# A change to a kernel

A Trainium2 kernel in raw Bass. Each change is traced through the code before it is run; then its result is given, and at the end why.

## The inputs

From the reference program:

~~~python
kernel_name = 'mk_gnn_resnorm_d4_gnn_r8_b9cd20'
~~~

The reference program's inputs, by name, type and shape:

~~~text
x: float32 [6250, 96]
src: int32 [106250]
dst: int32 [106250]
edge_attr_4: float32 [106250, 4]
edge_weight: float32 [106250]
L0_gnn_W1: float32 [96, 96]
L0_gnn_b1: float32 [96]
L0_gnn_W2: float32 [96, 96]
L0_gnn_b2: float32 [96]
L1_gnn_Wl1: float32 [96, 96]
L1_gnn_bl1: float32 [96]
L1_gnn_Wr1: float32 [96, 96]
L1_gnn_Wl2: float32 [96, 96]
L1_gnn_bl2: float32 [96]
L1_gnn_Wr2: float32 [96, 96]
L2_gnn_mlp_w: float32 [96, 192]
L2_gnn_mlp_b: float32 [96]
L3_gnn_W_node: float32 [96, 96]
L3_gnn_b_node: float32 [96]
L3_gnn_g_node: float32 [96]
L3_gnn_beta_node: float32 [96]
L3_gnn_W_edge: float32 [4, 96]
L3_gnn_b_edge: float32 [96]
L3_gnn_g_edge: float32 [96]
L3_gnn_beta_edge: float32 [96]
L3_gnn_W_msg: float32 [288, 96]
L3_gnn_b_msg: float32 [96]
L3_gnn_g_msg: float32 [96]
L3_gnn_beta_msg: float32 [96]
~~~

## The kernel

This version passes the check below. Parts that the changes do not touch are left out, as marked.

~~~python
import concourse.bass as bass
from concourse import mybir
from contextlib import ExitStack
def build(nc, x, pairs, weight_rows, edges, tails, mats_dram, rows_dram, bias_rows, cols, w_edge, out, N, E, F, FE):
    mats = list(mats_dram)
    fp32, bf16, fp16, i32 = mybir.dt.float32, mybir.dt.bfloat16, mybir.dt.float16, mybir.dt.int32
    ALU, ACT, AX = mybir.AluOpType, mybir.ActivationFunctionType, mybir.AxisListType
    P, U = 128, 8
    GE = P * U
    NG = -(-E // GE)
    NG += -NG % 4
    NT = NG * U
    FT, RT = E // P, E % P
    NPAD_E = NG * GE - E
    NB = -(-N // P)
    CB = 7
    assert NB % CB == 0 and F % 32 == 0 and F < P and RT
    NCH = NB // CB
# ... lines 19 to 47 left out
    with ctx:
# ... lines 49 to 52 left out
        def sem(name):
            return ctx.enter_context(nc.semaphore(name))
# ... lines 55 to 73 left out
        TAB = sb("TAB", [P, NB, F])
# ... lines 75 to 86 left out
        bias_bc = sb("bias_bc", [P, F])
# ... lines 88 to 182 left out
        def in_tab(n):
            fourth[0] += n
            assert fourth[0] <= NB * F
            return TAB[:, :, :].rearrange("p b f -> p (b f)")[:, fourth[0] - n:fourth[0]]
# ... lines 187 to 208 left out
        ps45 = pb("ps45", [P, 8, P])
# ... lines 210 to 221 left out
        class Chain:
            def __init__(self, eng, semaphore, base, length):
                self.eng, self.sem, self.base, self.length, self.n = eng, semaphore, base, length, 0
            def __call__(self, ins):
                self.n += 1
                ins.then_inc(self.sem, 1)
                self.eng.wait_ge(self.sem, self.base + self.n)
            def done(self):
                assert self.n == self.length, (self.n, self.length)
# ... lines 231 to 234 left out
        tabf = TAB[:, :, :].rearrange("p b f -> p (b f)")
# ... lines 236 to 263 left out
        windows_ps = [(ps01, ps67[:, 0:4, :]), (ps45, ps67[:, 4:8, :])]
# ... lines 265 to 281 left out
        with nc.Block() as block:
            @block.vector
            def _(eng):
                N_DVE = 92
                link = Chain(eng, s_dve, 0, N_DVE)
                def less(n, out, full):
                    eng.wait_ge(s_act, n + 1)
                    link(nc.vector.tensor_tensor(out, full, ea_part[n], ALU.subtract))
                    eng.sem_inc(s_less, 1)
                def edge_weights(link):
# ... lines 292 to 294 left out
                    link(nc.vector.tensor_tensor(wm, wf, w6[:, :, :], ALU.subtract))
                    link(nc.vector.tensor_scalar(wpart, w6[:, :, :], rowsel[:, 0:1], None, ALU.mult))
                    link(nc.vector.tensor_copy(w6[:, :, :], wm))
                    link(nc.vector.tensor_tensor(wf, wm, w6[:, :, :], ALU.subtract))
# ... lines 299 to 325 left out
                link(nc.vector.tensor_copy(spread_in[0:NG, 0, :], tmin[0:NG, :].to_broadcast([NG, P])))
                link(nc.vector.tensor_copy(spread_in[0:NG, 1, :], tmax[0:NG, :].to_broadcast([NG, P])))
# ... lines 328 to 340 left out
                link(nc.vector.tensor_tensor(by_group, by_group, gathB.unsqueeze(2).to_broadcast([P, NGATH, U]), ALU.subtract))
# ... lines 342 to 344 left out
                link(nc.vector.tensor_tensor(dstrel[:, :, :], dstrel[:, :, :], grpB.unsqueeze(2).to_broadcast([P, NG, U]), ALU.subtract))
                link(nc.vector.tensor_copy(base_row[0:1, :], grpB[0:1, :]))
                link(nc.vector.tensor_scalar(group_base[0:1, :], grpB[0:1, :], float(NP), None, ALU.min))
                link(nc.vector.tensor_tensor(base_run[0:1, :], ps23[0:1, 4, 0:NG], base_row[0:1, :], ALU.subtract))
# ... lines 349 to 363 left out
                def to_bound(h):
                    return bound[0:NVT, h * HV:(h + 1) * HV].unsqueeze(2).to_broadcast([NVT, HV, P])
# ... lines 366 to 380 left out
                for h in range(2):
                    eng.wait_ge(s_fetch[h], 32 * HV)
                    link(nc.vector.tensor_copy(by_window(run_a, h), run_of(1, h)))
                    link(nc.vector.tensor_tensor(by_window(run_b, h), by_window(run_a, h), to_bound(h), ALU.subtract))
# ... lines 385 to 405 left out
                wlink = Chain(eng, s_dve, N_DVE, 5)
# ... lines 407 to 413 left out
            def _(eng):
# ... lines 415 to 434 left out
                for sel, lo, hi in ((0, 0, 3 * CU), (1, 3 * CU, 5 * CU), (2, 5 * CU, 6 * CU)):
                    eng.affine_select(out=rowsel[:, sel:sel + 1], in_=rowsel[:, sel:sel + 1], compare_op=ALU.is_ge, fill=0.0,
                                      base=-lo, pattern=[[0, 1]], channel_multiplier=1).then_inc(s_sel, 1)
                    eng.wait_ge(s_sel, 2 * sel + 1)
                    eng.affine_select(out=rowsel[:, sel:sel + 1], in_=rowsel[:, sel:sel + 1], compare_op=ALU.is_ge, fill=0.0,
                                      base=hi - 1, pattern=[[0, 1]], channel_multiplier=-1).then_inc(s_sel, 1)
                    eng.wait_ge(s_sel, 2 * sel + 2)
                def fetch_runs(h, after):
                    eng.wait_ge(s_dve, after)
                    eng.sem_inc(loop_gate, 1)
# ... lines 445 to 454 left out
            def _(eng):
                eng.dma_start(first_i, edges["dst"][0:1, :].to_broadcast([P, FT])).then_inc(s_first, 16)
# ... lines 457 to 489 left out
            def _(eng):
# ... lines 491 to 499 left out
                nc.tensor.matmul(flat(ps45[:, 0:4, :])[:, 0:5 * F], ones_row[0:1, :], brow[0:1, 0:5, :].rearrange("a b f -> a (b f)"),
# ... lines 501 to 517 left out
            def _(eng):
# ... lines 519 to 526 left out
                for part, source, after in ((0, ea_all, 0), (1, ea_rest, 1), (2, ea_rest, 2)):
                    if after:
                        eng.wait_ge(s_less, after)
                    nc.scalar.activation(ea_part[part], source, ACT.Copy).then_inc(s_act, 1)
                eng.wait_ge(s_pe, 3)
                nc.scalar.activation(flat(bias_all[:, :, :]), flat(ps45[:, 0:4, :])[:, 0:5 * F], ACT.Copy).then_inc(s_bias, 1)
# ... lines 533 to 537 left out
        def one_hot(eng, dest, g, offsets):
            return nc.vector.tensor_tensor(dest, offsets[:, :].unsqueeze(1).to_broadcast([P, U, P]),
                                           dstrel[:, bass.ds(g, 1), :].rearrange("p a u -> p (a u)").unsqueeze(2).to_broadcast([P, U, P]),
# ... lines 541 to 546 left out
        def start_phase(link, target):
# ... lines 548 to 550 left out
            link.eng.sem_inc(loop_gate, 1)
# ... lines 552 to 609 left out
        row_ps = [ps01, ps23, ps45]
        degT_ps = ps45[:, 4, 0:NB]
        apply_ps = [flat(ps45[:, 0:4, :])[:, 0:3 * F], flat(ps45[:, 4:8, :])[:, 0:3 * F]]
# ... lines 613 to 615 left out
        def bc(ap):
            return ap.unsqueeze(2).to_broadcast([P, CB, F])
        def rows_of(r):
            return X if r in (3, 5) else TAB
# ... lines 620 to 627 left out
        with nc.Block() as block:
# ... lines 629 to 683 left out
            def _(eng):
# ... lines 685 to 688 left out
                def rem(n):
# ... lines 690 to 694 left out
                    nc.gpsimd.tensor_tensor(rem3[n % 2], rows_of(r)[:, b, :], Hs[:, b, 0:F], ALU.subtract).then_inc(rem_up, 1)
                def low(n):
# ... lines 697 to 699 left out
                    nc.gpsimd.tensor_tensor(Hs[:, b, 2 * F:3 * F], rem3[n % 2], Hs[:, b, F:2 * F], ALU.subtract).then_inc(parts_up, 1)
# ... lines 701 to 714 left out
                def stray_rows(r):
                    with eng.Fori(0, S) as i:
# ... lines 717 to 720 left out
                        eng.sem_inc(loop_gate, 1)
# ... lines 722 to 740 left out
                eng.sem_inc(loop_gate, 1)
# ... lines 742 to 746 left out
            def _(eng):
                def count_row(c):
                    eng.wait_ge(counted, c + 1)
                    nc.scalar.activation(aggX[:, c * CW:(c + 1) * CW].rearrange("p (h n) -> p h n", h=2),
                                         row_ps[c % 3][0:F + 1, :, :].rearrange("p (h b) n -> p h (b n)", h=2)[:, :, 0:CW // 2],
                                         ACT.Copy).then_inc(deg_rows, 1)
                def evacuate(q):
# ... lines 754 to 759 left out
                    if 4 * j + 4 <= VW:
                        nc.scalar.activation(blk[g % 3][:, :, 4 * j * WN:(4 * j + 4) * WN].rearrange("p b (h d) -> p h b d", h=2), two,
                                             ACT.Copy).then_inc(evac, 1)
                    else:
                        nc.scalar.activation(blk[g % 3][:, :, 4 * j * WN:P], two[:, 0, :, 0:P - 4 * j * WN], ACT.Copy).then_inc(evac, 1)
                def hi(n):
# ... lines 766 to 773 left out
                    nc.scalar.activation(Hs[:, b, 0:F], rows_of(n // NCH + 1)[:, b, :], ACT.Copy).then_inc(hi_up, 1)
                def mid(n):
# ... lines 776 to 778 left out
                    nc.scalar.activation(Hs[:, b, F:2 * F], rem3[n % 2], ACT.Copy).then_inc(mid_up, 1)
                def turn(n):
                    c = n % NCH
                    eng.wait_ge(turn_up, n + 1)
                    nc.scalar.activation(aggT[:, c * CW:(c + 1) * CW], flat(turn_ps[0:F, 0:CB, :]), ACT.Copy).then_inc(turned, 1)
                def node_T(r, c):
# ... lines 785 to 787 left out
                    nc.scalar.activation(xT[0:F, :], flat(ps01[0:F, 0:CB, :]), ACT.Copy).then_inc(rb_x, 1)
# ... lines 789 to 806 left out
                for c in range(NCH):
                    hi(c)
                    if c == 0:
                        eng.wait_ge(deg_out, 16)
                    else:
                        mid(c - 1)
# ... lines 813 to 816 left out
                mid(NCH - 1)
                for q in range(2 * NCH, NBLK * EV):
                    evacuate(q)
                for r in range(1, ROUNDS):
# ... lines 821 to 823 left out
                    if r == 1:
                        for c in range(NCH):
                            hi(r * NCH + c)
                            if c:
                                mid(r * NCH + c - 1)
                                turn(r * NCH + c - 1)
                        mid(r * NCH + NCH - 1)
# ... lines 831 to 837 left out
                    if r in PAIRED:
                        hi(r * NCH)
                        hi(r * NCH + 1)
                        mid(r * NCH)
                        hi(r * NCH + 2)
                        mid(r * NCH + 1)
# ... lines 844 to 846 left out
                    if r in PAIRED:
                        for c in range(2, NEARLY - 1):
                            hi(r * NCH + c + 1)
                            mid(r * NCH + c)
                        mid(r * NCH + NEARLY - 1)
# ... lines 852 to 855 left out
                    if r in PAIRED:
                        for c in range(NEARLY, NCH):
                            hi(r * NCH + c)
                            mid(r * NCH + c)
            @block.vector
            def _(eng):
                S = strays(eng)
                eng.sem_inc(l_acc, 1)
                def keys(t):
                    if t % 4 == 0:
                        if t >= 12:
                            eng.wait_ge(built, t - 8)
                        nc.vector.tensor_tensor(srchot[(t // 4) % 3], iota_key[:, 0:P].unsqueeze(1).to_broadcast([P, 4, P]),
                                                slo_w[:, t:t + 4].unsqueeze(2).to_broadcast([P, 4, P]), ALU.is_equal)
# ... lines 870 to 872 left out
                def window_hots(piece):
                    a, b = (0, HALF) if piece == 0 else (HALF, NV * NVT)
                    nc.vector.tensor_tensor(hot[:, a * WN:b * WN].rearrange("p (v d) -> p v d", d=WN),
                                            iota0[:, 0:WN].unsqueeze(1).to_broadcast([P, b - a, WN]),
                                            relT[:, a:b].unsqueeze(2).to_broadcast([P, b - a, WN]), ALU.is_equal).then_inc(hot_up, 1)
                def gather_hots(r, k):
# ... lines 879 to 881 left out
                    nc.vector.tensor_tensor(gathot[kk % 2][:, :, :], iota_key[:, 0:P].unsqueeze(1).to_broadcast([P, U, P]),
                                            grel[:, k, :].unsqueeze(2).to_broadcast([P, U, P]), ALU.is_equal).then_inc(gathot_up, 1)
# ... lines 884 to 899 left out
                def stray_sums(r, n_next):
                    link = Chain(eng, l_link, 3 * r + S * (4 * r), 3)
# ... lines 902 to 905 left out
                    eng.sem_inc(loop_gate, 1)
                    with eng.Fori(0, S) as i:
                        n, t = i + S * r, i % NT
                        link = Chain(eng, l_link, (i + S * r) * 4 + (3 * r + 3), 4)
                        eng.sem_inc(loop_gate, 1)
# ... lines 911 to 927 left out
                klink = Chain(eng, kw_link, 0, 5)
# ... lines 929 to 936 left out
                dlink = Chain(eng, deg_up, 1, 4)
# ... lines 938 to 941 left out
                for c in range(NCH):
                    b = slice(c * CB, (c + 1) * CB)
                    nc.vector.tensor_tensor(TAB[:, b, :], X[:, b, :], bc(dinv[:, b]), ALU.mult).then_inc(rows_up, 1)
# ... lines 945 to 950 left out
                def first(r, c):
# ... lines 952 to 954 left out
                    link = Chain(eng, e_link, sum(NCH * base[i] for i in range(1, r)) + c * base[r], base[r])
# ... lines 956 to 959 left out
                    if r == 1:
                        nc.vector.scalar_tensor_tensor(out=TAB[:, b, :], in0=got_ps, scalar=0.0, in1=bc(dinv2[:, b]),
                                                       op0=ALU.max, op1=ALU.mult).then_inc(rows_up, 1)
                        eng.wait_ge(rows_up, NCH + c + 1)
                        eng.sem_inc(prod_read, 1)
# ... lines 965 to 972 left out
                    if r == 3:
                        nc.vector.tensor_scalar(TAB[:, b, :], t, 0.0, None, ALU.max).then_inc(rows_up, 1)
                    elif r != 1:
                        link(nc.vector.tensor_reduce(s1[c % 2], t, AX.X, ALU.add))
                        link(nc.vector.tensor_scalar(s1[c % 2], s1[c % 2], -1.0 / F, None, ALU.mult))
                        eng.sem_inc(centre, 1)
# ... lines 979 to 981 left out
                def second_half(r, c):
# ... lines 983 to 985 left out
                    link = Chain(eng, inv_link, 2 * n, 2)
# ... lines 987 to 989 left out
                def low(n):
# ... lines 991 to 993 left out
                    nc.vector.tensor_tensor(Hs[:, b, 2 * F:3 * F], rem3[n % 2], Hs[:, b, F:2 * F], ALU.subtract).then_inc(parts_up, 1)
                def last_rem(n):
# ... lines 996 to 999 left out
                    nc.vector.tensor_tensor(rem3[n % 2], rows_of(r)[:, b, :], Hs[:, b, 0:F], ALU.subtract).then_inc(rem_up, 1)
                def node_sums(r, c):
# ... lines 1002 to 1004 left out
                    add = bias_all[:, r - 1, :].unsqueeze(1).to_broadcast([P, CB, F])
# ... lines 1006 to 1088 left out
            def _(eng):
# ... lines 1090 to 1125 left out
                def turn(n):
# ... lines 1127 to 1130 left out
                    for j in range(CB):
                        last = nc.tensor.transpose(turn_ps[0:F, j, :], TAB[:, c * CB + j, :], ident[:, :])
# ... lines 1133 to 1140 left out
                def node_T(r, c):
                    n = (r - 3) * NCH + c
                    node = X if r == 3 else TAB
# ... lines 1144 to 1310 left out
        p_T, p_xT, p_pmm, p_p, p_tab = sem("p_T"), sem("p_xT"), sem("p_pmm"), sem("p_p"), sem("p_tab")
# ... lines 1312 to 1316 left out
        er_banks = ps45
# ... lines 1318 to 1362 left out
        def stddev(eng, tt3, s1, v1, root):
# ... lines 1364 to 1368 left out
            eng.sem_inc(loop_gate, 1)
# ... lines 1370 to 1377 left out
        with nc.Block() as block:
            @block.gpsimd
            def _(eng):
                S = strays(eng)
                with eng.Fori(0, S) as i:
# ... lines 1383 to 1386 left out
                    eng.sem_inc(loop_gate, 1)
# ... lines 1388 to 1390 left out
                for k in range(NWG):
# ... lines 1392 to 1395 left out
                    eng.sem_inc(loop_gate, 1)
# ... lines 1397 to 1401 left out
            def _(eng):
# ... lines 1403 to 1409 left out
                for c in range(NCH):
                    eng.wait_ge(p_p, c + 1)
                    eng.dma_start(table[c * CW:(c + 1) * CW, :].rearrange("(b p) f -> p b f", p=P), TAB[:, c * CB:(c + 1) * CB, :]).then_inc(p_tab, 16)
                eng.wait_ge(p_tab, 16 * NCH)
            @block.scalar
            def _(eng):
                def new_rows(c):
# ... lines 1417 to 1419 left out
                    nc.scalar.activation(newT[c % 2][0:F, :], flat(ps45[0:F, 0:CB, :]), ACT.Copy).then_inc(p_xT, 1)
                def source_operands(c):
                    eng.wait_ge(p_pmm, c + 1)
                    nc.scalar.activation(TAB[:, c * CB:(c + 1) * CB, :], ps67[:, 0:CB, 0:F], ACT.Copy).then_inc(p_p, 1)
                def turned_rows(i):
# ... lines 1425 to 1428 left out
                    nc.scalar.activation(node_xT[i % 2][0:F, 0:wide], node_T_ps[:, 0:wide], ACT.Copy).then_inc(nd_xT, 1)
                def evacuate(u):
# ... lines 1431 to 1435 left out
                    nc.scalar.activation(wadj[:, :, at:at + wide], build_ps[u % 3][:, :, 0:wide], ACT.Copy).then_inc(evac, 1)
# ... lines 1437 to 1461 left out
            def _(eng):
                S = strays(eng)
                eng.wait_ge(s_back, 96)
                link = Chain(eng, k_link, 0, 13)
# ... lines 1466 to 1496 left out
                def stray_sums():
                    eng.sem_inc(loop_gate, 1)
                    with eng.Fori(0, S) as i:
                        n, t = i + S * ROUNDS, i % NT
                        link = Chain(eng, l_link, i * 5 + S * (4 * ROUNDS) + 3 * ROUNDS, 5)
                        eng.sem_inc(loop_gate, 1)
# ... lines 1503 to 1561 left out
                def first(c):
                    link = Chain(eng, nd_link, max(4 * c - 1, 0), 3)
# ... lines 1564 to 1570 left out
                    eng.sem_inc(nd_read, 1)
                    ln_first(link, t, s1r[c % 2])
                    eng.sem_inc(nd_var, 1)
                    link.done()
                def second(c):
                    link = Chain(eng, nd_link, min(4 * c + 6, 4 * NCH - 1), 1)
# ... lines 1577 to 1585 left out
            def _(eng):
# ... lines 1587 to 1602 left out
                def stray_products():
                    eng.sem_inc(loop_gate, 1)
# ... lines 1605 to 1670 left out
                def turn_result(c):
# ... lines 1672 to 1674 left out
                    for j in range(CB):
                        last = nc.tensor.transpose(ps45[0:F, j, :], X[:, c * CB + j, :], ident[:, :])
# ... lines 1677 to 1691 left out
                    source_product(c)
        bn = sb("bn", [F, 40])
        bn_sd, bn_pe, bn_link = sem("bn_sd"), sem("bn_pe"), sem("bn_link")
        BN_LINKS = 9
        def bcol(i):
            return bn[:, i:i + 1]
        def batchnorm(eng, link, total, square, count, gamma, beta, at, var_up, sd_up, n):
            mean, var, tmp, scale, shift = bcol(at + 2), bcol(at + 3), bcol(at + 4), bcol(at), bcol(at + 1)
            link(nc.vector.tensor_scalar(mean, total, 1.0 / count, None, ALU.mult))
            link(nc.vector.tensor_scalar(var, square, 1.0 / count, None, ALU.mult))
            link(nc.vector.tensor_tensor(tmp, mean, mean, ALU.mult))
            link(nc.vector.tensor_tensor(var, var, tmp, ALU.subtract))
            link(nc.vector.tensor_scalar(var, var, 0.0, None, ALU.max))
            eng.sem_inc(var_up, 1)
            eng.wait_ge(sd_up, n + 1)
            link(nc.vector.reciprocal(var, var))
            link(nc.vector.tensor_tensor(scale, var, cvec(gamma), ALU.mult))
            link(nc.vector.tensor_tensor(tmp, mean, scale, ALU.mult))
            link(nc.vector.tensor_tensor(shift, cvec(beta), tmp, ALU.subtract))
        def batch_stddev(eng, at, var_up, sd_up, n):
            eng.wait_ge(var_up, n + 1)
            nc.scalar.activation(bcol(at + 3), bcol(at + 3), ACT.Sqrt, bias=eps_col[0:F, 0:1]).then_inc(sd_up, 1)
        bn_var = sem("bn_var")
        def edge_constants(engine, eng):
            if engine == "scalar":
                batch_stddev(eng, 0, bn_var, bn_sd, 0)
            if engine == "tensor":
                eng.wait_ge(bn_link, BN_LINKS + 4)
                nc.tensor.matmul(ps23[0:1, 0, 0:F], bcol(1), mat("Wfeat"), start=True, stop=True).then_inc(bn_pe, 1)
            if engine == "vector":
                link = Chain(eng, bn_link, 0, EDGE_LINKS)
                link(nc.vector.tensor_scalar(bcol(6), cvec("b_edge"), 0.0, None, ALU.max))
                link(nc.vector.tensor_tensor(bcol(7), bcol(6), bcol(6), ALU.mult))
                link(nc.vector.scalar_tensor_tensor(out=est[:, 0:1], in0=bcol(6), scalar=-float(NPAD_E), in1=est[:, 0:1],
                                                    op0=ALU.mult, op1=ALU.add))
                link(nc.vector.scalar_tensor_tensor(out=est[:, 1:2], in0=bcol(7), scalar=-float(NPAD_E), in1=est[:, 1:2],
                                                    op0=ALU.mult, op1=ALU.add))
                batchnorm(eng, link, est[:, 0:1], est[:, 1:2], E, "g_edge", "beta_edge", 0, bn_var, bn_sd, 0)
                eng.wait_ge(bn_pe, 1)
                link(nc.vector.tensor_tensor(crow[0:1, :], ps23[0:1, 0, 0:F], bias("b_msg"), ALU.add))
                link(nc.vector.tensor_scalar(mat("Wfeat"), mat("Wfeat"), bcol(0), None, ALU.mult))
                link.done()
# ... lines 1734 to 1744 stand in the diff
        MSG0 = NG + 24
        names = "oh ohb ohT ohTs er ers pre hs relu msq".split()
        q = {name: sem(f"q_{name}") for name in names}
        q_win = [sem("q_win0"), sem("q_win1")]
        q_pass, f_stat, f_deg = sem("q_pass"), sem("f_stat"), sem("f_deg")
        tabf = TAB[:, :, :].rearrange("p b f -> p (b f)")
        UF = U * F
        hsum = big3[:, 0:UF]
        OUT, HOTS, SUMS = WIN, WIN + 1, WIN + 1 + F
        US = U * SUMS
        operand = [o.rearrange("p (u n) -> p u n", n=SUMS) for o in (
            oh_room[:, 0:US], work_all[:, CB * P:CB * P + US], tabf[:, 0:US], tabf[:, US:2 * US])]
        assert US <= 2 * GE and US <= 2 * CB * P
        oh32 = [o[:, :, 0:HOTS] for o in operand]
        h32 = [o[:, :, HOTS:SUMS] for o in operand]
        UB = U * (HOTS + 1)
        ohb = [tabf[:, 2 * US:2 * US + UB].bitcast(bf16)[:, r * UB:(r + 1) * UB].rearrange("p (u n) -> p u n", n=HOTS + 1)[:, :, 0:HOTS] for r in range(2)]
        ohT_sb = big2[:, 0:GE // 2].bitcast(bf16).rearrange("p (u e) -> p u e", e=P)
        rows_zero, neg_in = sem("rows_zero"), sem("neg_in")
        ohT_ps = ps45[0:HOTS, 0:4, :].rearrange("p b n -> p (b n)").bitcast(bf16).rearrange("p (u e) -> p u e", e=P)
        NODE_SQ, NODE_BN, NODE_MM, NODE_TILES = 4, 12, 14, 3
        NADD = -(-NB // NODE_TILES)
        NODE_AT = {NODE_MM + 2 * i: i for i in range(NADD)}
        assert NODE_SQ + NCH < NODE_BN and max(NODE_AT) + 1 < NG
        nb_var, nb_sd, nb_link, nf_add = sem("nb_var"), sem("nb_sd"), sem("nb_link"), sem("nf_add")
        NB_LINKS = BN_LINKS + 5
        sq_scratch = tabf[0:F, 2 * US + UB:2 * US + UB + CW]
        assert 2 * US + UB + CW <= NB * F
        node_cols, nodes_scale = work[3][0:F, 2 * F:3 * F + 1], work[3][0:F + 1, F:2 * F]
        gram = big2[0:F, GE // 2:GE // 2 + F]
        gram_diag = big2[0:F, GE // 2 + 3 * F:GE // 2 + 4 * F]
        negative = big2[0:1, GE // 2 + F:GE // 2 + F + 3 * F // 2].bitcast(bf16)
        NODE_PS = SUMS + SUMS % 2
        assert NODE_PS + NODE_TILES * F <= 4 * P
        node_ps = [t[:, NODE_PS:NODE_PS + NODE_TILES * F].rearrange("p (b f) -> p b f", f=F) for t in (ps6, ps7)]
        first_pass = bcol(38)
        with nc.Block() as block:
            @block.gpsimd
            def _(eng):
                K = passes(eng)
                with eng.Fori(0, K) as k:
                    for g in range(NG):
                        eng.wait_ge(q["hs"], k * NG + max(g - NROW + 3, 2))
                        if g == NROW - 1:
                            eng.wait_ge(q_pass, k + 1)
                        eng.sem_inc(loop_gate, 1)
                        for u in range(U):
                            eng.indirect_dma_start(
                                out=rows[g % NROW][:, u, :], out_offset=None, in_=table[:, :],
                                in_offset=bass.IndirectOffsetOnAxis(ap=idx_all[:, g, u:u + 1], axis=0)).then_inc(gathered[g % NROW], 16)
            @block.sync
            def _(eng):
                K = passes(eng)
                eng.wait_ge(p_split, 1)
                for r in range(2):
                    eng.dma_start(qtable[NP + r * (P // 2):NP + (r + 1) * (P // 2), :], qpad[r * (P // 2):(r + 1) * (P // 2), :]).then_inc(m_q[r], 16)
                for c in range(NCH):
                    eng.wait_ge(p_split, c + 2)
                    eng.dma_start(qtable[c * CW:(c + 1) * CW, :].rearrange("(b p) f -> p b f", p=P), qst3[c % 2]).then_inc(m_q[c % 2], 16)
                for r in range(2):
                    eng.wait_ge(m_q[r], Q_STORED[r])
                eng.dma_start(aggX[F:F + 1, 0:NP], degrow.rearrange("(a b) p -> a (b p)", a=1)).then_inc(f_deg, 16)
                eng.wait_ge(f_deg, 16)
                eng.wait_ge(rows_zero, 7)
                for r in range(2):
                    eng.dma_start(qwin[r][OUT:OUT + 1, :], negative).then_inc(neg_in, 16)
                eng.wait_ge(neg_in, 32)
                with eng.Fori(0, K) as k:
                    eng.wait_ge(q_pass, k + 1)
                    eng.sem_inc(loop_gate, 1)
                    for g in range(NG):
                        at = eng.value_load(basek_i[0:1, g:g + 1], min_val=0, max_val=NP)
                        eng.wait_ge(q["pre"], k * NG + g + 1)
                        eng.dma_start(qwin[g % 2][0:WIN, :], qtable[bass.ds(at, WIN), :]).then_inc(q_win[g % 2], 16)
                        if g % EGC == EGC - 1:
                            c = g // EGC
                            eng.wait_ge(q["er"], k * NG + g + 3)
                            eng.dma_start(ea_chunk[c % 2][0:KE, :, :, :].rearrange("p g h e -> p (g h e)"), eaT_dram[(c + 2) % ECH, :, :]).then_inc(m_ea[c % 2], 16)
                    for i in range(2):
                        eng.wait_ge(m_ea[i], k * (ECH // 2 * 16) + (ECH // 2 + 1) * 16)
                        eng.sem_inc(loop_gate, 1)
# ... lines 1826 to 1832 stand in the diff
                        eng.wait_ge(p_mm, c - 1)
                    nc.scalar.activation(nodesT[c % 2][0:F, :], flat(psA[c % 2][0:F, 0:CB, :]), ACT.Copy).then_inc(p_xT, 1)
                def node_features(c):
                    eng.wait_ge(p_mm, c + 1)
                    w = min(CW, N - c * CW) - 4 * P
                    if w < CW - 4 * P:
                        nc.scalar.activation(rT[:, c * CW + 4 * P + w:(c + 1) * CW], ps7[0:F, w:CW - 4 * P], ACT.Relu, bias=cvec("b_node"))
                    nc.scalar.activation(rT[:, c * CW:c * CW + 4 * P], ps6[0:F, :], ACT.Relu, bias=cvec("b_node"),
# ... lines 1841 to 1851 stand in the diff
                with eng.Fori(0, K) as k:
                    def wait(name, g):
                        eng.wait_ge(q[name], k * NG + g + 3)
                    def features(g, r):
                        wait("er", g)
                        wait("pre", g - 1)
                        nc.scalar.activation(big[0:F, :], flat(ps01[0:F, :, :]), ACT.Relu, bias=cvec("b_edge")).then_inc(q["ers"], 1)
                    def messages(g, r):
                        wait("hs", g)
                        eng.wait_ge(summed, k * NG + MSG0 + g + 1)
                        nc.scalar.activation(h32[g % 4], hsum.rearrange("p (u f) -> p u f", f=F), ACT.Relu).then_inc(q["relu"], 1)
                    def narrow_hots(g, s):
                        wait("oh", g)
                        wait("ohT", g - 2)
                        nc.scalar.activation(ohb[s % 2], oh32[s], ACT.Copy).then_inc(q["ohb"], 1)
                    for g in range(2):
                        narrow_hots(g, g)
                        features(g, g)
                    def ones_below(c):
                        nc.scalar.activation(spare[F:F + 1, c * CW:(c + 1) * CW], one_col[F:F + 1, 0:1].to_broadcast([1, CW]), ACT.Copy)
                    def node_squares(c):
                        w = min(CW, N - c * CW)
                        eng.wait_ge(f_stat, k * NCH + c + 1)
                        nc.scalar.activation(sq_scratch[:, 0:w], rT[:, c * CW:c * CW + w], ACT.Square, accum_out=bcol(16 + c)).then_inc(f_stat, 1)
                    for g in range(NG):
                        messages(g, g % 2)
                        if g + 2 < NG:
                            narrow_hots(g + 2, (g + 2) % 4)
                            features(g + 2, g % 2)
                        if NODE_SQ <= g < NODE_SQ + NCH:
                            ones_below(g - NODE_SQ)
                            node_squares(g - NODE_SQ)
                        if g == NODE_BN:
                            batch_stddev(eng, 8, nb_var, nb_sd, k)
            @block.vector
            def _(eng):
                K = passes(eng)
                for name in names:
                    eng.sem_inc(q[name], 2)
# ... lines 1891 to 1920 stand in the diff
                link(nc.vector.tensor_copy(base_run[0:1, :], base_row[0:1, :]))
                link(nc.vector.memset(msq[:, :], 0.0))
                link(nc.vector.memset(gram, 0.0))
                link(nc.vector.memset(first_pass, 1.0))
                link.done()
                eng.wait_ge(p_mm, NCH)
                for r in range(2):
                    eng.wait_ge(m_q[r], Q_STORED[r])
                nc.vector.memset(big[F:P, :], 0.0).then_inc(rows_zero, 1)
                eng.wait_ge(rows_zero, 8)
                with eng.Fori(0, K) as k:
                    link = Chain(eng, k_link, k * 6 + 18, 6)
                    start_pass(link)
                    vlink = Chain(eng, v_link, k * 3, 3)
                    vlink(nc.vector.tensor_scalar(flat(w_all[:, :, :]), flat(dstrel[:, :, :]), iotak[:, 0:1], 0.0, ALU.subtract, ALU.is_lt))
                    vlink(nc.vector.tensor_scalar(work[0][:, 0:NG * U], flat(dstrel[:, :, :]), iotak[:, 0:1], float(WIN), ALU.subtract, ALU.is_ge))
                    vlink(nc.vector.tensor_tensor(flat(w_all[:, :, :]), flat(w_all[:, :, :]), work[0][:, 0:NG * U], ALU.max))
                    vlink.done()
                    eng.sem_inc(q_pass, 1)
                    def wait(name, g):
                        eng.wait_ge(q[name], k * NG + g + 3)
                    def hots(g, s, free=False):
                        if not free:
                            eng.wait_ge(summed, k * NG + MSG0 + (g + 1))
                        nc.vector.tensor_copy(oh32[s][:, :, OUT], w_all[:, g, :])
                        for u in range(U):
                            last = nc.vector.tensor_scalar(oh32[s][:, u, 0:WIN], iotak[:, 0:WIN], dstrel[:, g, u:u + 1],
                                                           None, ALU.is_equal)
                        last.then_inc(q["oh"], 1)
                    def transposed(g, r):
                        wait("ohT", g)
                        wait("pre", g - 1)
                        nc.vector.tensor_copy(flat(ohT_sb[0:HOTS, :, :]), flat(ohT_ps)).then_inc(q["ohTs"], 1)
                    def add_rows(g):
                        wait("pre", g)
                        wait("relu", g - 1)
                        eng.wait_ge(gathered[g % NROW], k * M_GATHERED[g % NROW] + (W_GATHERED[g % NROW] + (g // NROW + 1) * (16 * U)))
                        nc.vector.tensor_tensor(hsum.rearrange("p (u f) -> p u f", f=F), ps23[:, :, 0:F], rows[g % NROW][:, :, :], ALU.add).then_inc(q["hs"], 1)
                    def accumulate_sums(g, r):
                        add = accumulate(eng, aggT, g, (ps6, ps7)[r][0:F, 0:WIN])
                        eng.wait_ge(summed, k * NG + MSG0 + g + 5)
                        eng.wait_ge(acc_done, k * NG + MSG0 + g + 2)
# ... lines 1963 to 1965 left out
                    def node_norm():
                        nlink = Chain(eng, nb_link, k * NB_LINKS, NB_LINKS)
                        nlink(nc.vector.tensor_reduce(bcol(15), bn[:, 24:24 + 2 * NCH], AX.X, ALU.add))
                        eng.wait_ge(f_stat, k * NCH + NCH + 1)
                        nlink(nc.vector.tensor_reduce(bcol(23), bn[:, 16:16 + NCH], AX.X, ALU.add))
                        batchnorm(eng, nlink, bcol(15), bcol(23), N, "g_node", "beta_node", 8, nb_var, nb_sd, k)
                        nlink(nc.vector.tensor_scalar(node_cols[:, 0:F], ident[0:F, 0:F], bcol(8), first_pass, ALU.mult, ALU.mult))
                        nlink(nc.vector.tensor_scalar(node_cols[:, F:F + 1], bcol(9), first_pass, None, ALU.mult))
                        return nlink
                    def node_add(i):
                        tiles = slice(i * NODE_TILES, min(NB, (i + 1) * NODE_TILES))
                        nc.vector.tensor_tensor(X[:, tiles, :], X[:, tiles, :], node_ps[(NODE_MM + 2 * i) % 2][:, 0:tiles.stop - tiles.start, :], ALU.add).then_inc(nf_add, 1)
                    def step(g, nlink):
                        r = g % 2
                        add_rows(g)
                        if g + 2 < NG:
                            hots(g + 2, (g + 2) % 4, free=g < 2)
                        if g:
                            accumulate_sums(g - 1, 1 - r)
                        if g - 1 in NODE_AT:
                            node_add(NODE_AT[g - 1])
                        if g + 2 < NG:
                            transposed(g + 2, r)
                        if g == NODE_BN:
                            return node_norm()
                        if g == NODE_BN + 2:
                            nlink(nc.vector.tensor_copy(nodes_scale, node_ps[(NODE_BN + 1) % 2][0:F + 1, 0, :]))
                            nlink.done()
                    hots(0, 0, free=True)
                    hots(1, 1, free=True)
                    transposed(0, 0)
                    transposed(1, 1)
                    nlink = None
                    for g in range(NG):
                        nlink = step(g, nlink) or nlink
                    accumulate_sums(NG - 1, 1)
                    eng.wait_ge(acc_done, k * NG + MSG0 + (NG + 2))
                    wait("msq", NG - 1)
                    end_pass(link)
                    link(nc.vector.memset(first_pass, 0.0))
                    link(nc.vector.tensor_tensor(gram_diag, gram, ident[0:F, 0:F], ALU.mult))
                    link(nc.vector.tensor_reduce(msq[:, :], gram_diag, AX.X, ALU.add))
                    link.done()
            @block.tensor
# ... lines 2010 to 2016 stand in the diff
                    for j in range(CB):
                        last = nc.tensor.transpose(psA[c % 2][0:F, j, :], X[:, c * CB + j, :], ident[:, :])
                    last.then_inc(p_T, 1)
                def products(c):
                    eng.wait_ge(p_xT, NCH + c + 1)
                    eng.wait_ge(p_q, c + 1)
                    for j in range(CB):
                        last = nc.tensor.matmul(ps45[:, j, 0:F], nodesT[c % 2][0:F, j * P:(j + 1) * P], mat("Wdst"), start=True, stop=True)
                    last.then_inc(p_qmm, 1)
                    if c:
                        eng.wait_ge(p_r, c)
                    nc.tensor.matmul(ps6[0:F, :], mat("Wnode"), nodesT[c % 2][0:F, 0:4 * P], start=True, stop=True)
                    nc.tensor.matmul(ps7[0:F, 0:CW - 4 * P], mat("Wnode"), nodesT[c % 2][0:F, 4 * P:CW], start=True, stop=True).then_inc(p_mm, 1)
                eng.wait_ge(bn_link, EDGE_LINKS)
                nc.tensor.matmul(ps45[:, 0, 0:F], ones_row[0:1, :], crow[0:1, :], start=True, stop=True).then_inc(bn_pe, 1)
                turn_nodes(0)
                for c in range(NCH):
                    if c + 1 < NCH:
                        turn_nodes(c + 1)
                    products(c)
                eng.wait_ge(p_xT, 2 * NCH)
                eng.wait_ge(p_r, NCH)
                eng.wait_ge(p_q, NCH + 1)
                eng.wait_ge(rows_zero, 8)
                with eng.Fori(0, K) as k:
                    def wait(name, g):
                        eng.wait_ge(q[name], k * NG + g + 3)
                    def operands(g, s):
                        r = s % 2
                        wait("ohb", g)
                        wait("ohTs", g - 1)
                        for u in range(U):
                            last = nc.tensor.transpose(ohT_ps[:, u, :], ohb[r][:, u, :], identb[:, :])
                        last.then_inc(q["ohT"], 1)
                        c, e = divmod(g, EGC)
                        if e == 0:
                            eng.wait_ge(m_ea[c % 2], k * (ECH // 2 * 16) + (c // 2 + 1) * 16)
                        wait("ers", g - 1)
                        for u in range(U):
                            last = nc.tensor.matmul(ps01[0:F, u, :], w6_all[:, u % UH, :], ea_chunk[c % 2][:, e, u // UH, :], start=True, stop=True)
                        last.then_inc(q["er"], 1)
                    def preact(g, r, half):
                        wait("ers", g)
                        wait("ohTs", g)
                        wait("hs", g - 1)
                        eng.wait_ge(q_win[r], (k * (NG // 2) + half) * 16 + 16)
                        for u in range(U):
                            nc.tensor.matmul(ps23[:, u, 0:F], big[:, u * P:(u + 1) * P], M[:, mats.index("Wfeat"), :], start=True, stop=False)
                            for part in range(3):
                                last = nc.tensor.matmul(ps23[:, u, 0:F], ohT_sb[:, u, :], qwin[r][:, part * F:(part + 1) * F],
                                                        start=False, stop=part == 2)
                        last.then_inc(q["pre"], 1)
                    def node_result(i):
                        if i == 0:
                            eng.wait_ge(nb_link, k * NB_LINKS + NB_LINKS)
                        for j, b in enumerate(range(i * NODE_TILES, min(NB, (i + 1) * NODE_TILES))):
                            last = nc.tensor.matmul(node_ps[(NODE_MM + 2 * i) % 2][:, j, :], spare[0:F + 1, b * P:(b + 1) * P], nodes_scale, start=True, stop=True)
                        return last
                    def sums(g, s):
                        r = s % 2
# ... lines 2077 to 2109 left out
        with nc.Block() as block:
# ... lines 2111 to 2117 left out
            def _(eng):
                link = Chain(eng, bn_link, EDGE_LINKS, FINAL_LINKS)
# ... lines 2120 to 2125 left out
                eng.sem_inc(f_d, 1)
                eng.wait_ge(bn_pe, 3)
                link(nc.vector.tensor_copy(sums_scale, ps6[0:F + 1, 0:F]))
                link.done()
                eng.sem_inc(f_d, 1)
                def first(c):
                    link = Chain(eng, f_link, c * FIRST + max(c - 1, 0) * LAST, FIRST)
# ... lines 2133 to 2136 left out
                    eng.sem_inc(f_read, 1)
                    ln_first(link, ttf[c % 2], s1r[c % 2])
                    eng.sem_inc(nd_var, 1)
                    link.done()
                def second(c):
                    r = c % 2
                    link = Chain(eng, f_link, min(c + 2, NCH) * FIRST + c * LAST, LAST)
# ... lines 2144 to 2153 left out
            def _(eng):
                eng.wait_ge(f_d, 1)
                nc.tensor.transpose(ps6[0:F + 1, 0:F], scale_cols, ident[0:F, 0:F]).then_inc(bn_pe, 1)
# ... lines 2157 to 2183 left out
    N, F = a["x"].shape
# ... lines 2185 to 2202 left out
    P = 128
# ... lines 2204 to 2223 left out
~~~

## The check

Each version is built for the chip and then run in the instruction-level simulator with its race detector on. The run must end, and the outputs must be finite and agree with the reference within bounds. A version can fail by a data race, a semaphore race, a deadlock, NaN or inf, wrong values, a read of memory that it has not written, or a refusal by the build. The simulator fills memory that was never written with NaN and refuses most reads of bytes that still belong to an earlier tile. The race detector takes semaphore waits and drains, with what follows from them, as order. Queue order serves between TensorE's matmuls and transposes, except in the row-tile case below; on another engine it does not order a compute instruction's write after an earlier compute instruction's read, whatever the distance. It also counts as data races, when nothing orders them, two engines on one PSUM bank and 32-partition quadrant, reads included; two matmuls from different row tiles of one tiling mode into one bank and quadrant; and two Pool instructions in which different Q7 cores both read or both write the same 16 partitions, the cores being counted from each operand's start partition. A wait on an engine's compute instruction covers its earlier compute instructions. Most reads of SBUF or PSUM bytes last written under another tensor's name are refused, padding included.

## Change 1, to the kernel above

~~~diff
--- before.py
+++ after.py
@@ -1734,11 +1734,11 @@
         EDGE_LINKS = BN_LINKS + 6
         qparts = [t[:, :].bitcast(bf16)[:, 0:CB * 3 * F].rearrange("p (b t f) -> p b t f", t=3, f=F) for t in (big, big3)]
         qst3 = [t[:, :].bitcast(bf16)[:, 0:CB * 3 * F].rearrange("p (b c) -> p b c", c=3 * F) for t in (big, big3)]
-        qf = TAB[:, 0:CB, :]
+        qf = [TAB[:, i * CB:(i + 1) * CB, :] for i in range(2)]
         qpad = oh_room.bitcast(bf16)[:, 0:3 * F]
         nodesT = [work[2], work[3]]
         p_mm, p_q, p_r = sem("p_mm"), sem("p_q"), sem("p_r")
-        p_link, p_split, p_qmm = sem("p_link"), sem("p_split"), sem("p_qmm")
+        p_link, p_split, p_qmm, p_hi = sem("p_link"), sem("p_split"), sem("p_qmm"), sem("p_hi")
         m_q = [sem("m_q0"), sem("m_q1")]
         Q_STORED = [16 * (NCH - NCH // 2) + 16, 16 * (NCH // 2) + 16]
         v_link = sem("v_link")
@@ -1826,7 +1826,6 @@
             @block.scalar
             def _(eng):
                 K = passes(eng)
-                edge_constants("scalar", eng)
                 def node_rows(c):
                     eng.wait_ge(p_T, NCH + c + 1)
                     if c >= 2:
@@ -1841,11 +1840,17 @@
                                          accum_out=bcol(24 + 2 * c))
                     nc.scalar.activation(rT[:, c * CW + 4 * P:c * CW + 4 * P + w], ps7[0:F, 0:w], ACT.Relu, bias=cvec("b_node"),
                                          accum_out=bcol(25 + 2 * c)).then_inc(p_r, 1)
+                def target_high(c):
+                    eng.wait_ge(p_q, c + 2)
+                    eng.wait_ge(m_q[c % 2], c // 2 * 16 + 16)
+                    nc.scalar.activation(qparts[c % 2][:, :, 0, :], qf[c % 2], ACT.Copy).then_inc(p_hi, 1)
+                edge_constants("scalar", eng)
+                node_rows(0)
                 for c in range(NCH):
-                    node_rows(c)
-                    if c:
-                        node_features(c - 1)
-                node_features(NCH - 1)
+                    if c + 1 < NCH:
+                        node_rows(c + 1)
+                    target_high(c)
+                    node_features(c)
                 eng.wait_ge(p_r, NCH)
                 eng.wait_ge(m_q[0], Q_STORED[0])
                 eng.sem_inc(loop_gate, 1)
@@ -1891,30 +1896,32 @@
                 eng.sem_inc(acc_done, MSG0 - NWG + 2)
                 eng.sem_inc(f_stat, 1)
                 nc.vector.memset(qpad, 0.0).then_inc(p_split, 1)
+                edge_constants("vector", eng)
+                eng.wait_ge(bn_pe, 2)
+                nc.vector.tensor_copy(bias_bc[:, :], ps45[:, 0, 0:F]).then_inc(p_q, 1)
+                eng.wait_ge(p_q, 1)
                 for c in range(2):
                     nc.vector.memset(ea_chunk[c][KE:P, :, :, :].rearrange("p g h e -> p (g h e)"), 0.0).then_inc(rows_zero, 1)
                     nc.vector.memset(qwin[c], 0.0).then_inc(rows_zero, 1)
                 nc.vector.memset(flat(ohT_sb), 0.0).then_inc(rows_zero, 1)
                 nc.vector.memset(negative[:, F:3 * F], 0.0).then_inc(rows_zero, 1)
                 nc.vector.memset(negative[:, 0:F], -1e30).then_inc(rows_zero, 1)
-                edge_constants("vector", eng)
-                eng.wait_ge(bn_pe, 2)
-                nc.vector.tensor_copy(bias_bc[:, :], ps45[:, 0, 0:F]).then_inc(p_q, 1)
-                eng.wait_ge(p_q, 1)
+                def with_bias(c):
+                    eng.wait_ge(p_qmm, c + 1)
+                    nc.vector.tensor_tensor(qf[c % 2], ps45[:, 0:CB, 0:F], bias_bc[:, :].unsqueeze(1).to_broadcast([P, CB, F]), ALU.add).then_inc(p_q, 1)
                 def target_operands(c):
                     hi, mid, lo = (qparts[c % 2][:, :, part, :] for part in range(3))
-                    link = Chain(eng, p_link, c * 4, 4)
-                    eng.wait_ge(p_qmm, c + 1)
-                    link(nc.vector.tensor_tensor(qf, ps45[:, 0:CB, 0:F], bias_bc[:, :].unsqueeze(1).to_broadcast([P, CB, F]), ALU.add))
-                    eng.sem_inc(p_q, 1)
-                    eng.wait_ge(m_q[c % 2], c // 2 * 16 + 16)
-                    link(nc.vector.tensor_copy(hi, qf))
-                    link(nc.vector.tensor_tensor(qf, qf, hi, ALU.subtract))
-                    link(nc.vector.tensor_copy(mid, qf))
+                    link = Chain(eng, p_link, c * 2, 2)
+                    eng.wait_ge(p_hi, c + 1)
+                    link(nc.vector.tensor_tensor(qf[c % 2], qf[c % 2], hi, ALU.subtract))
+                    link(nc.vector.tensor_copy(mid, qf[c % 2]))
                     link.done()
-                    nc.vector.tensor_tensor(lo, qf, mid, ALU.subtract).then_inc(p_split, 1)
+                    nc.vector.tensor_tensor(lo, qf[c % 2], mid, ALU.subtract).then_inc(p_split, 1)
                     eng.wait_ge(p_split, c + 2)
+                with_bias(0)
                 for c in range(NCH):
+                    if c + 1 < NCH:
+                        with_bias(c + 1)
                     target_operands(c)
                 link = Chain(eng, k_link, 13, 5)
                 link(nc.vector.tensor_copy(iotak[:, :], iota0[:, :]))
@@ -2010,7 +2017,6 @@
             def _(eng):
                 K = passes(eng)
                 eng.sem_inc(summed, MSG0 - NWG + 4)
-                edge_constants("tensor", eng)
                 def turn_nodes(c):
                     if c >= 2:
                         eng.wait_ge(p_xT, NCH + c - 1)
~~~

### Trace

1. The diff, in order.
 - Constants: `qf` becomes a list of two views, TAB blocks 0..6 and 7..13. A new semaphore `p_hi` is added beside `p_link`, `p_split` and `p_qmm`.
 - Scalar, first part: `edge_constants("scalar", eng)` leaves its place after `K = passes(eng)`.
 - Scalar, second part: `target_high(c)` is added (reads `qf[c % 2]`, writes part 0 of `qparts[c % 2]`, increments `p_hi`). `edge_constants("scalar", eng)` is called after the helper definitions, and the loop is skewed with `node_rows(0)` in front.
 - Vector: `edge_constants("vector", eng)`, the wait on `bn_pe` 2 and the `bias_bc` copy move above the seven `rows_zero` memsets. `with_bias(c)` is split out, and the `p_link` chain shrinks from 4 to 2 per chunk.
 - Tensor: the line `edge_constants("tensor", eng)` is removed. The hunk header `-2010,7 +2017,6` shows one line fewer and none added.

2. `qf`. CB is 7, so `qf[1]` is TAB[:, 7:14, :]. This lies inside TAB if NB is at least 14, which two chunks give; `NCH` chunks are looped in parity pairs. Block `c` writes `qf[c % 2]` in `with_bias(c)`. The earlier user of the same view is chunk c-2, whose last read is the `lo` subtract. `with_bias(2)` is issued within trip c = 1, after `target_operands(0)` ended with `eng.wait_ge(p_split, 2)`. ScalarE's read of `qf[0]` for chunk 0 is covered by `eng.wait_ge(p_hi, 1)`. Closed.

3. `target_high`. Trip c = 0 waits for `p_q` 2. The bias copy gives 1 and `with_bias(0)` gives 2. Trip 1 waits for 3, given by `with_bias(1)`. Its write to `qparts[c % 2]` needs the previous store from that buffer done: for c = 2 it waits `m_q[0]` at 2//2*16+16 = 32, which is the `qpad` store plus the chunk 0 store. Could those two stores be in flight together so that partial counts mix? The chunk 0 store needs `p_split` 2, which follows `p_hi` 1, which follows `m_q[0]` at 16. The counts are therefore full multiples in turn. An SBUF-to-SBUF Copy is a legal ScalarE form. Closed.

4. `p_link`. The chain is `Chain(eng, p_link, c * 2, 2)` with two `link(...)` calls, so `done()` holds. Chunk 0 waits for 1 and 2, chunk 1 for 3 and 4. The `lo` subtract reads `mid` after that wait. Closed.

5. Scalar, skewed loop, and its partner on TensorE. `products(0)` waits `p_xT` NCH+1 and `p_q` 1. `with_bias(1)` waits `p_qmm` 2, issued in `products(1)` after waits for `p_xT` NCH+2 and `p_q` 2. `node_rows(1)` comes before `target_high(0)` on ScalarE, so that value arrives. `products(1)` then waits `p_r` 1 only after the `p_qmm` increment, and `node_features(0)` supplies it after `target_high(0)`. `ps45` is rewritten only after `p_q` c+1, which covers the VectorE read of chunk c-1. No cycle lies in the skewed loops themselves.

6. Who now increments `bn_pe`? VectorE's `edge_constants` does `eng.wait_ge(bn_pe, 1)` before the `crow` addition. The matmul that supplies that value is in the tensor branch: `nc.tensor.matmul(ps23[0:1, 0, 0:F], bcol(1), mat("Wfeat"), ...).then_inc(bn_pe, 1)`. After the change, is that branch still called?
 - The function is defined after the preceding block has closed, so no earlier block can call it.
 - In the changed tensor body the printed order is `K = passes(eng)`, `eng.sem_inc(summed, ...)`, the definitions of `turn_nodes` and `products`, then `eng.wait_ge(bn_link, EDGE_LINKS)`. There is no call among them.
 - Lines 2077 to 2109 are left out, but they follow this wait on the same queue, as part of `sums` and the pass loop, so nothing there can run before it.
 - The numbers agree with exactly three suppliers: edge matmul 1, `crow` matmul 2 (`eng.wait_ge(bn_pe, 2)`), final transpose 3 (`eng.wait_ge(bn_pe, 3)`). The third stands in a later block.

7. Values at that point. VectorE chain `bn_link` starts at 0. The four links before `batchnorm` give 4. Inside it, the first five links give 9, then `bn_var` is raised. ScalarE's `batch_stddev` waits for it, computes the Sqrt and raises `bn_sd` to 1. Four more links give 13, which is `BN_LINKS + 4` with BN_LINKS = 9. Then comes `eng.wait_ge(bn_pe, 1)` with `bn_pe` at 0.
 - TensorE waits `bn_link` at `EDGE_LINKS` = 9 + 6 = 15. Links 14 and 15 are the `crow` add and the `Wfeat` scaling, both behind VectorE's wait for `bn_pe`.
 - TensorE's next `bn_pe` increment, the `ones_row` matmul, is behind its own wait for 15.
 So VectorE holds at `bn_pe` 0 < 1 and TensorE holds at `bn_link` 13 < 15, each waiting for the other.

8. Could another queue break the cycle? ScalarE passes its Sqrt and stops in `node_rows(0)` at `p_T` NCH+1, which comes from `turn_nodes(0)` behind TensorE's wait. SyncE sends the two `qpad` stores after `p_split` 1, then waits `p_split` 2. GpSimd waits inside its pass loop on `q["hs"]` or `q_pass`, both driven later by VectorE. None of them raises `bn_pe` or `bn_link`.

9. Could something fail before the stop? The new instructions (`target_high`, `with_bias`, moved memsets) all stand behind the stopped waits. What runs before is the same `qpad` memset, its two stores, and the thirteen `bn_link` operations with the Sqrt; the scalar call merely sits below some definitions. Operand shapes of new instructions match: [P, 7, F] on both sides. No build refusal is visible.

10. Weighing. The buffers and counts of the new pipeline close (steps 2 to 5). The removed tensor call is a certain fault on every schedule: `bn_pe` never reaches 1, so `bn_link` never reaches 15. The forecast is a hang in this block, before any output is formed.

Verdict before the run: it deadlocks (chance of passing: 2 in 100).

### Result

The version deadlocked.

~~~text
DeadlockException: Deadlock detected!
simulate(): machine quiescent with 41 timeline(s) still parked — deadlock:
  core 0 I-35247: parked on SemWait { wait: SyncWait { sync_type: semaphore, id: 238, ant_name: Some("q_pass"), wait_mode: sem_ge_reg, wait_value: None, wait_reg: Some("Pool_tmp_35244") }, receive_overhead_ns: 8 }
  core 0 I-38033: parked on SemWait { wait: SyncWait { sync_type: semaphore, id: 220, ant_name: Some("p_split"), wait_mode: sem_ge_imm, wait_value: Some(2), wait_reg: None }, receive_overhead_ns: 0 }
  core 0 I-39875: parked on SemWait { wait: SyncWait { sync_type: semaphore, id: 207, ant_name: Some("p_T"), wait_mode: sem_ge_imm, wait_value: Some(8), wait_reg: None }, receive_overhead_ns: 8 }
  core 0 I-41398: parked on SemWait { wait: SyncWait { sync_type: semaphore, id: 213, ant_name: Some("bn_pe"), wait_mode: sem_ge_imm, wait_value: Some(1), wait_reg: None }, receive_overhead_ns: 7 }
  core 0 I-45807: parked on SemWait { wait: SyncWait { sync_type: semaphore, id: 214, ant_name: Some("bn_link"), wait_mode: sem_ge_imm, wait_value: Some(15), wait_reg: None }, receive_overhead_ns: 29 }
[cut]
~~~

## Trying a fix

Steps 6 and 7 of the trace found this fault. The message shows it: I-41398 parked on `bn_pe` at 1 is VectorE's wait before the `crow` link, and I-45807 parked on `bn_link` at 15 is TensorE's wait for `EDGE_LINKS`. The removed call `edge_constants("tensor", eng)` has to return ahead of that wait.

~~~diff
--- before.py
+++ after.py
@@ -2018,4 +2018,5 @@
                 K = passes(eng)
                 eng.sem_inc(summed, MSG0 - NWG + 4)
+                edge_constants("tensor", eng)
                 def turn_nodes(c):
                     if c >= 2:
~~~

The restored matmul waits for `bn_link` 13, which VectorE reaches alone with ScalarE's Sqrt, and raises `bn_pe` to 1, so links 14 and 15 follow. The skewed loops then run for the first time: `p_hi`, the second `qf` view in TAB, and the later memsets could show a second fault, such as a race with the `qpad` stores or an uncovered read. The printed waits appear to order them, so passing is likely. Chance of passing: 77 in 100.

The patched version passed the check.

The run confirms that the restored call ends the deadlock and that the rest of the change passes the check; the patched version was not run on a chip. The patch cures the fault and adds no order beyond the call that the change removed. It gives up none of the skewed loops, `p_hi` or the second `qf` view. The run did not test those parts separately.

## Why change 1 failed

The rule comes from the code: an increment can satisfy a semaphore wait only if it is not itself behind that wait. Before the change, the call in the tensor body, ahead of the `EDGE_LINKS` wait, protected these lines.
A chip would hang too: the waits are the kernel's own, and the Trainium skill's page "Debugging Trainium Hangs" lists unsatisfiable semaphore waits as a cause of hangs. That was not run.

The trace in hindsight. The forecast was right. Step 6 decided it, and step 7's counts hold.
Step 8 is false in "both driven later by VectorE": the first `q["hs"]` waits need 2, which `eng.sem_inc(q[name], 2)` supplies at the start of VectorE's body. `q_pass` and the higher `q["hs"]` counts come later, and the message shows Pool parked on `q_pass`.
Step 9 is therefore incomplete in "What runs before is the same `qpad` memset, its two stores, and the thirteen `bn_link` operations with the Sqrt": Pool's gathers for the groups before `NROW - 1` wait for nothing behind the stop. `NROW` is set in lines left out; if it is above 1, as the `max(g - NROW + 3, 2)` suggests, those gathers are also issued.
The `p_T` value 8 gives NCH = 7, so step 2's condition of at least 14 blocks is met by 49. The closures of steps 2 to 5 lie behind the stop, so the first run did not test them. The patched version ran through those loops and passed, which agrees with them.

To carry over. When a helper called once per engine has its calls moved around, check that each engine's call is still there. Then check that the call whose increment another engine waits for stands ahead of any wait on its own queue that the other engine can satisfy only after receiving that increment.
